# A change to a kernel

A Trainium2 kernel in raw Bass. Each change is traced through the code before it is run; then its result is given, and at the end why.

## The inputs

The reference program's inputs, by name, type and shape:

~~~text
x: float32 [8, 1024, 128]
adj: int32 [8, 1024, 1024]
L0_gnn_W: float32 [256, 128]
L0_gnn_b: float32 [128]
L1_gnn_Wqkv: float32 [384, 128]
L1_gnn_bqkv: float32 [384]
L1_gnn_Wo: float32 [128, 128]
L1_gnn_bo: float32 [128]
L1_gnn_ln1_g: float32 [128]
L1_gnn_ln1_b: float32 [128]
L1_gnn_W1: float32 [512, 128]
L1_gnn_b1: float32 [512]
L1_gnn_W2: float32 [128, 512]
L1_gnn_b2: float32 [128]
L1_gnn_ln2_g: float32 [128]
L1_gnn_ln2_b: float32 [128]
~~~

## The kernel

This version passes the check below. Parts that the changes do not touch are left out, as marked.

~~~python
import concourse.bass as bass
from concourse import mybir
from contextlib import ExitStack
fp32 = mybir.dt.float32
bf16 = mybir.dt.bfloat16
i32 = mybir.dt.int32
ALU = mybir.AluOpType
ACT = mybir.ActivationFunctionType
AX = mybir.AxisListType
B, N, C = 8, 1024, 128
P = 128
T = N // P
HALF = N // 2
TH = T // 2
S = 25
LW = 32
DEST, COUNT = 25, 26
HEADS, D = 8, 16
DFF = 4 * C
FC = DFF // P
EPS = 1e-5
SCALE = 1.0 / D ** 0.5
MASKED = -float(2 ** 100)
GROUP = 4
SPAN = P // GROUP
PAIRS = 2 * T
UNITS = 4
SAFE = (60.0 / SCALE) ** 2
CHUNKS = 8
CW = N // CHUNKS
FINE_SIZES = [6, 8, 10, 12, 18, 25]
SIZES = [8, 12, 16, 20, 25]
Q_PART = [0, 0, 1, 1, 0, 2]
K_PART = [0, 1, 0, 1, 2, 0]
SPLIT = len(Q_PART) * D
SHIFT = 3
MAGIC = float(0x5F3759DF)
CONTEXT_AFTER = {2: 0, 6: 1}
ROWS_AT = {1: 5, 2: 5, 3: 6}
FULL_AT = 49
RANKS_AT = 53
WARM_STATS, WARM_END = 8, 3
NORM_FROM = 12
BARS_FROM = 56
TURN_AT = 57
MASK_EVERY = 4
class Chain:
    def __init__(self, eng, sem):
        self.eng, self.sem, self.n = eng, sem, 0
    def step(self, ins):
        ins.then_inc(self.sem, 1)
        self.n += 1
    def settle(self):
        self.eng.wait_ge(self.sem, self.n)
    def link(self, ins):
        self.step(ins)
        self.settle()
def program(nc, x, adj, L0_W, L0_b, Wqkv, bqkv, Wo, bo, ln1_g, ln1_b, W1, b1, W2, b2, ln2_g, ln2_b, out):
    h_table = nc.dram_tensor("h_table", [N + 1, C], fp32).ap()
    h_rows = nc.dram_tensor("h_rows", [B, N, C], fp32).ap()
    lists = nc.dram_tensor("neighbour_lists", [N, LW], i32).ap()
    pooled = nc.dram_tensor("pooled_rows", [N, C], fp32).ap()
    parts_d = nc.dram_tensor("qk_parts", [3 * 2 * C, N], bf16).ap()
    ctx = ExitStack()
    with ctx:
        def sb(name, shape, dt=fp32):
            return ctx.enter_context(nc.sbuf_tensor(name, shape, dt))
        sem_ids = []
        def sem(name):
            s = ctx.enter_context(nc.semaphore(name))
            sem_ids.append(s.num)
            return s
        identf = sb("identf", [P, P])
        identb = sb("identb", [P, P], bf16)
        negident = sb("negident", [P, P], bf16)
        before = sb("before", [P, P], bf16)
        onesb = sb("onesb", [P, P], bf16)
        ones_row = sb("ones_row", [1, P])
        head_sum = sb("head_sum", [P, HEADS], bf16)
        prio_i = sb("prio_i", [P, N], i32)
        prio = prio_i[:, :].bitcast(fp32)
        node_i = sb("node_i", [P, T], i32)
        level_i = sb("level_i", [P, COUNT], i32)
        level = sb("level", [P, COUNT])
        w_l0 = sb("w_l0", [P, 2, C])
        wqkvT = sb("wqkvT", [P, 3 * C])
        woT = sb("woT", [P, C])
        w1T = sb("w1T", [P, DFF])
        w2T = sb("w2T", [P, FC, C])
        rows = sb("bias_rows", [P, 8, C])
        L0B, BV, BO, G1, B1R, B2, G2, B2R = range(8)
        bqk = sb("bqk", [P, 2])
        b1c = sb("b1c", [P, FC])
        xh = sb("xh", [P, T, C])
        adj_t = sb("adj_t", [P, 2, N], i32)
        adj_m = sb("adj_m", [P, N], i32)
        vals = sb("vals", [P, T, LW])
        lst = sb("lst", [P, T, LW], i32)
        rank_i = sb("rank_i", [P, T], i32)
        onehot = sb("onehot", [P, T, COUNT], bf16)
        above = sb("above", [P, T, COUNT], bf16)
        abovesum = sb("abovesum", [P, COUNT], bf16)
        rprod = sb("rprod", [P, T, COUNT])
        cnt = sb("cnt", [P, T])
        full = sb("full", [P, 1 + T])
        crowded = sb("crowded", [1 + T, 1])
        crowded_i = sb("crowded_i", [1 + T, 1], i32)
        cand = sb("cand", [P, T, CHUNKS * 8])
        left = sb("left", [P, 2, CHUNKS * 8])
        st1 = sb("st1", [P, T, 6]); mv1 = sb("mv1", [P, T, 2]); nw1 = sb("nw1", [P, 5, T])
        st2 = sb("st2", [P, T, 6]); st3 = sb("st3", [P, T, 6])
        mv23 = sb("mv23", [P, 2 * T, 2]); nw23 = sb("nw23", [P, 5, 2 * T])
        mv2, mv3 = mv23[:, 0:T, :], mv23[:, T:2 * T, :]
        nw2, nw3 = nw23[:, :, 0:T], nw23[:, :, T:2 * T]
        lsorted = sb("lsorted", [P, T, LW], i32)
        nb = sb("nb", [P, 2, S, C])
        agg = sb("agg", [P, 2, C])
        x1 = sb("x1", [P, T, C])
        h2 = sb("h2", [P, T, C])
        x1p = sb("x1p", [P, T, C])
        qs = sb("qs", [P, HEADS, N], bf16)
        ks = sb("ks", [P, HEADS, N], bf16)
        va = sb("va", [P, T, HEADS, SPAN])
        m1 = sb("m1", [P, T, N], bf16)
        barred = sb("barred", [P, T, N], bf16)
        ctx_raw = sb("ctx_raw", [P, HALF])
        shr = ctx_raw[0:HEADS * T, 0:P]
        rden = sb("rden", [P, TH, GROUP])
        ctxn = sb("ctxn", [P, T, C])
        shift = sb("shift", [P, HEADS * T])
        shf = sb("shf", [HEADS * T, P])
        shp = sb("shp", [HEADS * T, 3, P], bf16)
        nrm = sb("nrm", [HEADS, 4])
        nflag = sb("nflag", [1, 2])
        nflag_i = sb("nflag_i", [1, 1], i32)
        region = sb("region", [P, 12288])
        def view(at, shape):
            n = 1
            for k in shape:
                n *= k
            v = region[:, at:at + n]
            if len(shape) == 2:
                v = v.rearrange("p (a b) -> p a b", a=shape[0])
            return v
        turned = view(0, [N])
        y2 = view(0, [T, C])
        y = view(1024, [T, C])
        hid = view(2048, [FC, HALF])
        hl = view(4096, [T, C])
        h2T = view(4096, [N])
        sq = region[:, 4096:5120].bitcast(bf16).rearrange("p (a n) -> p a n", a=2)
        hT = view(5120, [N])
        aT = view(6144, [N])
        resid = view(5120, [2, N])
        ag = view(7168, [T, C])
        qkf = view(7168, [2, N])
        parts = region[:, 9216:12288].bitcast(bf16).rearrange("p (j a n) -> p j a n", j=3, a=2)
        keys = view(0, [T, N])
        probs = region[:, 8192:12288].rearrange("p (j a n) -> p j a n", j=4, a=2)
        wstage = region[:, 8192:10240]
        sc = ctx.enter_context(nc.psum_tensor("sc", [P, 4, HALF], fp32))
        cb = ctx.enter_context(nc.psum_tensor("cb", [P, 2, HALF], fp32))
        ax = ctx.enter_context(nc.psum_tensor("ax", [P, 2, HALF], fp32))
        ax0, ax1 = ax[:, 0, :], ax[:, 1, :]
        s_w_in = sem("w_in")
        s_wT_ready = sem("wT_ready")
        s_setup_dve = sem("setup_dve")
        s_zero_out = sem("zero_out")
        s_dve_chain = sem("dve_chain")
        s_x_in = sem("x_in")
        s_rstd1 = sem("rstd1")
        s_h_ready = sem("h_ready")
        s_h_rows_out = sem("h_rows_out")
        s_h_table_out = sem("h_table_out")
        s_adj_in0 = sem("adj_in0")
        s_adj_in1 = sem("adj_in1")
        s_adj_mask_in = sem("adj_mask_in")
        s_adj_used = sem("adj_used")
        s_m1_ready = sem("m1_ready")
        s_full_ready = sem("full_ready")
        s_full_rows = sem("full_rows")
        s_crowded = sem("crowded")
        s_rank_in = sem("rank_in")
        s_rank_counts = sem("rank_counts")
        s_ranks = sem("ranks")
        s_lists_out = sem("lists_out")
        s_lists_in = sem("lists_in")
        s_pool0 = sem("pool0")
        s_pool1 = sem("pool1")
        s_pool2 = sem("pool2")
        s_pool3 = sem("pool3")
        s_pool4 = sem("pool4")
        s_pool5 = sem("pool5")
        s_pool6 = sem("pool6")
        s_pool7 = sem("pool7")
        s_pooled_ready = sem("pooled_ready")
        s_pooled_out0 = sem("pooled_out0")
        s_pooled_out1 = sem("pooled_out1")
        s_nb_used = sem("nb_used")
        s_hl_in = sem("hl_in")
        s_ag_in = sem("ag_in")
        s_x1_in = sem("x1_in")
        s_hT_ready = sem("hT_ready")
        s_hT_sb = sem("hT_sb")
        s_aT_ready = sem("aT_ready")
        s_aT_sb = sem("aT_sb")
        s_lin_ready = sem("lin_ready")
        s_rstd2 = sem("rstd2")
        s_h2_near = sem("h2_near")
        s_h2_far = sem("h2_far")
        s_h2T_ready = sem("h2T_ready")
        s_h2T_sb = sem("h2T_sb")
        s_q_ready = sem("q_ready")
        s_k_ready = sem("k_ready")
        s_v_ready = sem("v_ready")
        s_qk_f = sem("qk_f")
        s_part_ready = sem("part_ready")
        s_mid_ready = sem("mid_ready")
        s_low_ready = sem("low_ready")
        s_parts_out0 = sem("parts_out0")
        s_parts_out1 = sem("parts_out1")
        s_parts_out2 = sem("parts_out2")
        s_qk_in0 = sem("qk_in0")
# ... lines 224 to 263 left out
        s_out_stored = sem("out_stored")
        sem_range = range(min(sem_ids), max(sem_ids) + 1)
        assert len(sem_range) == len(sem_ids)
        def clear_semaphores():
            nc.gpsimd.dma_reset()
            nc.gpsimd.sem_clear(sem_range)
            nc.all_engine_barrier()
        with nc.Block() as block:
            @block.gpsimd
            def _(pool):
# ... lines 274 to 289 left out
                pool.affine_select(out=head_sum[:, :], in_=head_sum[:, :], compare_op=ALU.is_ge, fill=0.0, base=D - 1,
                                   pattern=[[D, HEADS]], channel_multiplier=-1)
                pool.iota(prio_i[:, :], pattern=[[-1, N]], base=N, channel_multiplier=0)
                pool.iota(node_i[:, :], pattern=[[P, T]], base=0, channel_multiplier=1)
                pool.iota(level_i[:, :], pattern=[[1, COUNT]], base=0, channel_multiplier=0).then_inc(s_setup_dve, 1)
            @block.vector
            def _(dve):
                nc.vector.memset(agg[:, 0, :], 0.0)
                nc.vector.memset(lst[:, :, :], 0)
                dve.wait_ge(s_setup_dve, 3)
                nc.vector.tensor_copy(prio, prio_i[:, :])
                nc.vector.tensor_copy(level[:, :], level_i[:, :])
        clear_semaphores()
        def rows_of(t):
            return t[0:N, :].rearrange("(t p) c -> p t c", p=P)
        def moments(ch, src, st, mv, tiles=(0, T), fill=None):
            for h in range(tiles[0] // TH, tiles[1] // TH):
                if fill is not None:
                    fill(h)
                    ch.settle()
                for t in range(h * TH, (h + 1) * TH):
                    ch.step(nc.vector.bn_stats(st[:, t, :], src[:, t, :]))
            ch.settle()
            for t in range(*tiles):
                ch.step(nc.vector.bn_aggr(mv[:, t, :], st[:, t, :]))
            ch.settle()
        def inverse_roots(ch, mv, w, k, done):
            v = mv[:, k, 1]
            ch.step(nc.vector.tensor_scalar(w[:, 0, k], v, EPS, None, ALU.add))
            ch.link(nc.vector.tensor_scalar(w[:, 1, k], v, EPS, 0.5, ALU.add, ALU.mult))
            ch.link(nc.vector.tensor_scalar(w[:, 3, k].bitcast(i32), w[:, 0, k].bitcast(i32), 1, None,
                                            ALU.logical_shift_right))
            ch.link(nc.vector.tensor_scalar(w[:, 2, k].bitcast(i32), w[:, 3, k].bitcast(i32), -1.0, MAGIC,
                                            ALU.mult, ALU.add))
            for _ in range(3):
                ch.link(nc.vector.tensor_tensor(w[:, 3, k], w[:, 2, k], w[:, 2, k], ALU.mult))
                ch.link(nc.vector.tensor_tensor(w[:, 3, k], w[:, 3, k], w[:, 1, k], ALU.mult))
                ch.link(nc.vector.scalar_tensor_tensor(out=w[:, 2, k], in0=w[:, 3, k], scalar=1.5, in1=w[:, 2, k],
                                                       op0=ALU.subtract, op1=ALU.mult))
            ch.step(nc.vector.tensor_scalar(w[:, 4, k], w[:, 2, k], -1.0, None, ALU.mult))
            nc.vector.tensor_tensor(w[:, 3, k], mv[:, k, 0], w[:, 2, k], ALU.mult).then_inc(done, 1)
        def row_stats(ch, src, st, mv, w, done, tiles=(0, T), fill=None):
            moments(ch, src, st, mv, tiles, fill)
            inverse_roots(ch, mv, w, slice(*tiles), done)
        def slot(s, first, pooling, main, post):
            block_ctx = nc.Block()
            block = block_ctx.__enter__()
            OUT = [s_pooled_out0, s_pooled_out1]
            ADJ = [s_adj_in0, s_adj_in1]
            POOL = [s_pool0, s_pool1, s_pool2, s_pool3, s_pool4, s_pool5, s_pool6, s_pool7]
            PARTS_OUT = [s_parts_out0, s_parts_out1, s_parts_out2]
            sizes = SIZES if main else FINE_SIZES
            pieces = [(0, T)] if main else [(0, TH), (TH, T)]
            zbank, hbank = (cb, cb) if main else (sc[:, 0:2, :], sc[:, 2:4, :])
            def hid_bank(i):
                return sc[:, i - 2, :] if main and i in (2, 3) else hbank[:, i % 2, :]
            QK_IN = [s_qk_in0, s_qk_in1]
            QK_LOADS = 2 * len(Q_PART) * 16
            prepare = pooling and not main
            zero_row = first and not pooling
            W_LOADS = 16 * (1 + 3 + 1 + FC + 1 + 8 + 2 + FC)
            @block.sync
            def _(sp):
# ... lines 353 to 367 left out
                def graph(t, b):
                    return t[bass.ds(b, 1), :, :].rearrange("a (t p) c -> p (a t) c", p=P)
# ... lines 370 to 376 left out
                def load_adj(t):
                    if t >= 2:
                        sp.wait_ge(s_adj_used, t - 1)
                    sp.dma_start(adj_t[:, t % 2, :], adj[bass.ds(s + 2, 1), t * P:(t + 1) * P, :].rearrange("a p n -> p (a n)")).then_inc(ADJ[t % 2], 16)
                def load_xh():
                    sp.dma_start(xh[:, :, :], graph(x, s + 2)).then_inc(s_x_in, 16)
                if first and main:
                    load_xh()
# ... lines 385 to 393 left out
                if main:
# ... lines 395 to 411 left out
                    with sp.If(wide > 0):
                        sp.wait_ge(s_gshift_parts, 1)
                        for j in range(3):
                            sp.dma_start(qs[SPLIT + j:SPLIT + j + 1, :, :].rearrange("p h (t n) -> p (h t) n", t=T), shp[:, j, :]).then_inc(s_shift_in, 16)
                if post:
                    for n, (lo, hi) in enumerate(pieces):
                        sp.wait_ge(s_out_ready, n + 1)
                        sp.dma_start(out[bass.ds(s - 1, 1), lo * P:hi * P, :].rearrange("a (t p) c -> p (a t) c", p=P), y2[:, lo:hi, :]).then_inc(s_out_stored, 16)
                if first:
                    for t in range(2, T):
                        load_adj(t)
                    sp.wait_ge(s_h_ready, T)
                    sp.dma_start(graph(h_rows, s + 2), xh[:, :, :]).then_inc(s_h_rows_out, 16)
                    if pooling:
                        sp.wait_ge(s_pooled_ready, T)
                    sp.dma_start(rows_of(h_table), xh[:, :, :]).then_inc(s_h_table_out, 16)
                    sp.wait_ge(s_h_rows_out, 16)
                    sp.wait_ge(s_h_table_out, 16)
                if zero_row:
                    sp.wait_ge(s_zero_out, 16)
                if prepare:
                    sp.wait_ge(s_w_in, W_LOADS)
                if post:
                    sp.wait_ge(s_out_stored, 16 * len(pieces))
            @block.gpsimd
            def _(pool):
                def keep():
                    if post:
                        pool.wait_ge(s_out_ready, 1)
                    pool.wait_ge(s_h2_near, TH)
                    nc.gpsimd.tensor_copy(x1p[:, :, :], x1[:, :, :]).then_inc(s_kept, 1)
# ... lines 443 to 446 left out
                    def send(t):
                        pool.wait_ge(s_pooled_ready, t + 1)
                        pool.indirect_dma_start(out=pooled[:, :], out_offset=bass.IndirectOffsetOnAxis(ap=lsorted[:, t, DEST:DEST + 1], axis=0),
                                                in_=agg[:, t % 2, :], in_offset=None).then_inc(OUT[t % 2], 16)
# ... lines 451 to 454 left out
                        def gather(lo, hi):
                            for k in range(lo, hi):
                                pool.indirect_dma_start(out=nb[:, t % 2, k, :], out_offset=None, in_=h_table[:, :],
                                                        in_offset=bass.IndirectOffsetOnAxis(ap=lsorted[:, t, k:k + 1], axis=0)).then_inc(POOL[t], 16)
# ... lines 459 to 480 left out
            def _(dve):
                ch = Chain(dve, s_dve_chain)
                def add_halves(dst, src, j, ready, used, tiles=(0, T)):
                    for h in range(tiles[0] // TH, tiles[1] // TH):
                        dve.wait_ge(ready, h + 1)
                        ch.step(nc.vector.tensor_tensor(dst[:, h * TH:(h + 1) * TH, :], src[:, h, :].rearrange("p (t c) -> p t c", t=TH),
                                                        rows[:, j:j + 1, :].to_broadcast([P, TH, C]), ALU.add))
                    ch.settle()
                    dve.sem_inc(used, 1)
                def row(j, tiles):
                    return rows[:, j:j + 1, :].to_broadcast([P, tiles[1] - tiles[0], C])
                def scaled(v, g, tiles):
                    for t in range(*tiles):
                        ch.step(nc.vector.tensor_scalar(v[:, t, :], v[:, t, :], nw3[:, 4, t:t + 1], nw3[:, 3, t:t + 1], ALU.mult, ALU.add))
                    ch.settle()
                    k = slice(*tiles)
                    ch.link(nc.vector.tensor_tensor(v[:, k, :], v[:, k, :], row(g, tiles), ALU.mult))
                def residual(n):
                    tiles = pieces[n]
                    def fill(h):
                        dve.wait_ge(s_proj_ready, h + 1)
                        ch.step(nc.vector.scalar_tensor_tensor(out=y[:, h * TH:(h + 1) * TH, :], in0=h2[:, h * TH:(h + 1) * TH, :], scalar=0.0,
                                                               in1=cb[:, h, :].rearrange("p (t c) -> p t c", t=TH), op0=ALU.max, op1=ALU.add))
                    if main:
                        moments(ch, y, st3, mv3, tiles, fill)
                        dve.sem_inc(s_y_filled, 1)
                    else:
                        row_stats(ch, y, st3, mv3, nw3, s_rstd3, tiles, fill)
                        dve.wait_ge(s_rstd3, n + 1)
                def z_rows(n):
                    tiles = pieces[n]
                    k = slice(*tiles)
                    scaled(y, G1, tiles)
                    nc.vector.tensor_tensor(y[:, k, :], y[:, k, :], row(B1R, tiles), ALU.add).then_inc(s_z_ready, 1)
                    dve.wait_ge(s_z_ready, n + 1)
                def finish(n):
                    tiles = pieces[n]
                    k = slice(*tiles)
                    add_halves(y2, ax, B2, s_ffn_ready, s_ffn_used, tiles)
                    ch.link(nc.vector.tensor_tensor(y2[:, k, :], y2[:, k, :], y[:, k, :], ALU.add))
                    row_stats(ch, y2, st3, mv3, nw3, s_rstd4, tiles)
                    dve.wait_ge(s_rstd4, n + 1)
                    scaled(y2, G2, tiles)
                    ch.link(nc.vector.tensor_tensor(y2[:, k, :], y2[:, k, :], row(B2R, tiles), ALU.add))
                    nc.vector.tensor_tensor(y2[:, k, :], y2[:, k, :], x1p[:, k, :], ALU.add).then_inc(s_out_ready, 1)
                def linear():
                    dve.wait_ge(s_x1_in, 16)
                    def fill(h):
                        dve.wait_ge(s_lin_ready, h + 1)
                        v = x1[:, h * TH:(h + 1) * TH, :]
                        ch.step(nc.vector.scalar_tensor_tensor(out=v, in0=sc[:, h, :].rearrange("p (t c) -> p t c", t=TH), scalar=0.0, in1=v,
                                                               op0=ALU.max, op1=ALU.add))
                    moments(ch, x1, st2, mv2, fill=fill)
                def next_h2():
                    dve.wait_ge(s_rstd2, 1)
                    for t in range(TH, T):
                        nc.vector.tensor_scalar(h2[:, t, :], x1[:, t, :], nw2[:, 4, t:t + 1], nw2[:, 3, t:t + 1], ALU.mult, ALU.add).then_inc(s_h2_far, 1)
                def qk_parts():
                    for a in range(2):
                        dve.wait_ge(s_qk_f, 2 * a + 2)
                        nc.vector.tensor_copy(parts[:, 0, a, :], qkf[:, a, :]).then_inc(s_part_ready, 1)
                        dve.wait_ge(s_part_ready, a + 1)
                        ch.link(nc.vector.tensor_tensor(resid[:, a, :], qkf[:, a, :], parts[:, 0, a, :], ALU.subtract))
                        nc.vector.tensor_copy(parts[:, 1, a, :], resid[:, a, :]).then_inc(s_mid_ready, 1)
                        dve.wait_ge(s_mid_ready, a + 1)
                        nc.vector.tensor_tensor(parts[:, 2, a, :], resid[:, a, :], parts[:, 1, a, :], ALU.subtract).then_inc(s_low_ready, 1)
                    bv = rows[:, BV:BV + 1, :].rearrange("p a (h d) -> p a h d", d=D).to_broadcast([P, TH, HEADS, D])
                    for h in range(2):
                        dve.wait_ge(s_v_ready, h + 1)
                        nc.vector.tensor_tensor(va[:, h * TH:(h + 1) * TH, :, 0:D], sc[:, 2 + h, :].rearrange("p (t h d) -> p t h d", t=TH, d=D),
                                                bv, ALU.add).then_inc(s_v_sb, 1)
                def norm_flag():
                    dve.wait_ge(s_norms_ready, 1)
                    ch.link(nc.vector.tensor_reduce(nrm[:, 0:2], sc[0:HEADS, :, :].rearrange("p (a b) n -> p a (b n)", a=2), AX.X, ALU.max))
                    nc.vector.tensor_tensor(nrm[:, 2:3], nrm[:, 0:1], nrm[:, 1:2], ALU.mult).then_inc(s_norms_max, 1)
                    dve.wait_ge(s_norm_row, 1)
                    ch.link(nc.vector.tensor_reduce(nflag[0:1, 0:1], sc[0:1, 0, 0:HEADS], AX.X, ALU.max))
                    nc.vector.tensor_scalar(nflag_i[0:1, 0:1], nflag[0:1, 0:1], SAFE, None, ALU.is_gt).then_inc(s_nflag_ready, 1)
                    dve.wait_ge(s_nflag_ready, 1)
                    return dve.value_load(nflag_i[0:1, 0:1], min_val=0, max_val=1)
                def wide_maxima(wide):
                    with dve.If(wide > 0):
                        for i in range(HEADS * T):
                            dve.wait_ge(s_gscores, i + 1)
                            nc.vector.tensor_reduce(shift[:, i:i + 1], sc[:, 2 * (i % 2):2 * (i % 2) + 2, :].rearrange("p a n -> p (a n)"),
                                                    AX.X, ALU.max).then_inc(s_gmax, 1)
                        dve.wait_ge(s_gmax, HEADS * T)
                        nc.vector.tensor_scalar(shift[:, :], shift[:, :], -1.0, None, ALU.mult).then_inc(s_gshift, 1)
                        dve.wait_ge(s_gshift_row, 1)
                        nc.vector.tensor_copy(shf[:, :], sc[0:HEADS * T, 0, 0:P]).then_inc(s_gshift, 1)
                        dve.wait_ge(s_gshift, 2)
                        nc.vector.tensor_copy(shp[:, 0, :], shf[:, :]).then_inc(s_gshift, 1)
                        dve.wait_ge(s_gshift, 3)
                        nc.vector.tensor_tensor(shr[:, :], shf[:, :], shp[:, 0, :], ALU.subtract).then_inc(s_gshift, 1)
                        dve.wait_ge(s_gshift, 4)
                        nc.vector.tensor_copy(shp[:, 1, :], shr[:, :]).then_inc(s_gshift, 1)
                        dve.wait_ge(s_gshift, 5)
                        nc.vector.tensor_tensor(shp[:, 2, :], shr[:, :], shp[:, 1, :], ALU.subtract).then_inc(s_gshift_parts, 1)
                def list_pair(t0):
                    pair = (t0, t0 + 1)
                    for t in pair:
                        dve.wait_ge(ADJ[t % 2], 16 * (t // 2 + 1))
                        if t == T - 1 and post:
                            dve.wait_ge(s_out_stored, 16)
                        nc.vector.scalar_tensor_tensor(out=keys[:, (t + 1) % T, :], in0=adj_t[:, t % 2, :], scalar=0.0, in1=prio,
                                                       op0=ALU.not_equal, op1=ALU.mult).then_inc(s_adj_used, 1)
                    done = {}
                    for t in pair:
                        dve.wait_ge(s_adj_used, t + 1)
                        for c in range(CHUNKS):
                            ch.step(nc.vector.max(cand[:, t, 8 * c:8 * c + 8], keys[:, (t + 1) % T, c * CW:(c + 1) * CW]))
                        done[t] = ch.n
                    for r in range(4):
                        for t in pair:
                            dve.wait_ge(s_dve_chain, done[t])
                            src = left[:, t % 2, :] if r else cand[:, t, :]
                            ch.step(nc.vector.max(vals[:, t, 8 * r:8 * r + 8], src))
                            done[t] = ch.n
                        if r < 3:
                            for t in pair:
                                dve.wait_ge(s_dve_chain, done[t])
                                src = left[:, t % 2, :] if r else cand[:, t, :]
                                ch.step(nc.vector.match_replace(out=left[:, t % 2, :], in_to_replace=vals[:, t, 8 * r:8 * r + 8], in_values=src, imm_value=0.0))
                                done[t] = ch.n
                    ch.settle()
                def pool_tile(t):
                    if t == 0:
                        dve.wait_ge(s_lists_in, 16)
                    n = dve.value_load(lsorted[0:1, t, COUNT:COUNT + 1], min_val=0, max_val=S)
                    if t >= 2:
                        dve.wait_ge(OUT[t % 2], 16 * (t // 2))
                    for j, m in enumerate(sizes):
                        low = sizes[j - 1] if j else -1
                        with dve.If(n > low):
                            with dve.If(n < (m + 1)):
                                dve.wait_ge(POOL[t], 16 * m)
                                nc.vector.tensor_reduce(agg[:, t % 2, :], nb[:, t % 2, 0:m, :].rearrange("p k c -> p c k"), AX.X, ALU.max).then_inc(s_pooled_ready, 1)
                    dve.wait_ge(s_pooled_ready, t + 1)
                    dve.sem_inc(s_nb_used, 1)
                def find_crowded():
                    eighth = cand[:, :, :].rearrange("p t (c k) -> p t c k", k=8)[:, :, :, 7]
                    ch.link(nc.vector.tensor_reduce(full[:, 1:1 + T], eighth, AX.X, ALU.max))
                    nc.vector.tensor_reduce(full[:, 0:1], full[:, 1:1 + T], AX.X, ALU.max).then_inc(s_full_ready, 1)
                def crowded_tiles():
                    dve.wait_ge(s_full_rows, 1)
                    ch.link(nc.vector.tensor_reduce(crowded[:, :], ax0[0:1 + T, 0:P], AX.X, ALU.max))
                    ch.link(nc.vector.tensor_copy(crowded_i[:, :], crowded[:, :]))
                    any_tile = dve.value_load(crowded_i[0:1, 0:1], min_val=0, max_val=N)
                    with dve.If(any_tile > 0):
                        for t in range(T):
                            again = dve.value_load(crowded_i[1 + t:2 + t, 0:1], min_val=0, max_val=N)
                            key = keys[:, (t + 1) % T, :]
                            with dve.If(again > 0):
                                for r in range(4):
                                    v = vals[:, t, 8 * r:8 * r + 8]
                                    nc.vector.max(v, key).then_inc(s_crowded, 1)
                                    dve.wait_ge(s_crowded, 8 * t + 2 * r + 1)
                                    nc.vector.match_replace(out=key, in_to_replace=v, in_values=key, imm_value=0.0).then_inc(s_crowded, 1)
                                    dve.wait_ge(s_crowded, 8 * t + 2 * r + 2)
                            with dve.If(again < 1):
                                dve.sem_inc(s_crowded, 8)
                def make_lists():
                    ch.link(nc.vector.tensor_scalar(rprod[:, :, 0:S], vals[:, :, 0:S], 0.0, None, ALU.is_gt))
                    ch.link(nc.vector.tensor_reduce(cnt[:, :], rprod[:, :, 0:S], AX.X, ALU.add))
                    levels = level[:, :].rearrange("p (a v) -> p a v", a=1).to_broadcast([P, T, COUNT])
                    counts = cnt[:, :].rearrange("p (t a) -> p t a", a=1).to_broadcast([P, T, COUNT])
                    ch.step(nc.vector.tensor_tensor(above[:, :, :], counts, levels, ALU.is_gt))
                    ch.link(nc.vector.tensor_tensor(onehot[:, :, :], counts, levels, ALU.is_equal))
                    ch.link(nc.vector.tensor_reduce(rprod[:, 0, :], above[:, :, :].rearrange("p t v -> p v t"), AX.X, ALU.add))
                    nc.vector.tensor_copy(abovesum[:, :], rprod[:, 0, :]).then_inc(s_rank_in, 1)
                    ch.step(nc.vector.tensor_scalar(lst[:, :, 0:S], vals[:, :, 0:S], -1.0, float(N), ALU.mult, ALU.add))
                    ch.link(nc.vector.tensor_copy(lst[:, :, DEST:DEST + 1], node_i[:, :].rearrange("p (t a) -> p t a", a=1)))
                    nc.vector.tensor_copy(lst[:, :, COUNT:COUNT + 1], cnt[:, :].rearrange("p (t a) -> p t a", a=1)).then_inc(s_ranks, 1)
                def list_ranks():
                    dve.wait_ge(s_rank_counts, 1)
                    dve.wait_ge(s_rank_in, 1)
                    dve.wait_ge(s_ranks, 1)
                    ch.link(nc.vector.tensor_tensor(rprod[:, :, :], ax1[:, 0:T * COUNT].rearrange("p (t v) -> p t v", t=T), onehot[:, :, :], ALU.mult))
                    ch.link(nc.vector.tensor_reduce(cnt[:, :], rprod[:, :, :], AX.X, ALU.add))
                    nc.vector.tensor_copy(rank_i[:, :], cnt[:, :]).then_inc(s_ranks, 1)
                def context(u):
                    qh, g = divmod(u, 2)
                    dve.wait_ge(s_ctxT_raw, u + 1)
                    c = ax0.rearrange("p (t g d) -> p t g d", t=TH, g=GROUP)
                    ch.link(nc.vector.reciprocal(rden[:, :, :], c[:, :, :, D]))
                    r = rden[:, :, :].rearrange("p t (g a) -> p t g a", a=1).to_broadcast([P, TH, GROUP, D])
                    o = ctxn[:, qh * TH:(qh + 1) * TH, g * GROUP * D:(g + 1) * GROUP * D].rearrange("p t (g d) -> p t g d", d=D)
                    nc.vector.tensor_tensor(o, c[:, :, :, 0:D], r, ALU.mult).then_inc(s_ctxn_ready, 1)
                if prepare:
                    nc.vector.memset(qs[96:128, :, :].rearrange("p h n -> p (h n)").bitcast(i32), 0)
                    nc.vector.memset(ks[96:128, :, :], 1.0)
                    nc.vector.memset(va[:, :, :, :], 1.0)
                    for g in range(3):
                        dve.wait_ge(s_wT_ready, g + 1)
                        if g == 0:
                            nc.vector.tensor_copy(wqkvT[:, :], sc[:, 0, 0:3 * C])
                            nc.vector.tensor_copy(woT[:, :], sc[:, 0, 3 * C:4 * C])
                        elif g == 1:
                            nc.vector.tensor_copy(w1T[:, :], sc[:, 1, :])
                        else:
                            nc.vector.tensor_copy(w2T[:, :, :], sc[:, 2, :].rearrange("p (c o) -> p c o", c=FC))
                def bar_rows(kt):
                    dve.wait_ge(s_bar_counts, kt + 1)
                    nc.vector.scalar_tensor_tensor(out=barred[:, kt, 0:HALF], in0=ax1, scalar=0.5, in1=m1[:, kt, 0:HALF],
                                                   op0=ALU.add, op1=ALU.is_gt).then_inc(s_bar_ready, 1)
                if post and main:
                    residual(0)
                if main:
                    linear()
                    inverse_roots(ch, mv23, nw23, slice(0, 2 * T if post else T), s_rstd2)
                    next_h2()
                if post and main:
                    z_rows(0)
                if main:
                    qk_parts()
                if pooling and main:
                    pool_tile(0)
                if prepare:
                    dve.wait_ge(s_x_in, 16)
                    row_stats(ch, xh, st1, mv1, nw1, s_rstd1)
                if main:
                    wide = norm_flag()
                    wide_maxima(wide)
                if pooling and main:
                    pool_tile(1)
                if post and not main:
                    for n in range(2):
                        residual(n)
                        z_rows(n)
                if post:
                    for n in range(len(pieces)):
                        finish(n)
                if first and main:
                    dve.wait_ge(s_x_in, 16)
                    row_stats(ch, xh, st1, mv1, nw1, s_rstd1)
                if pooling and main:
                    pool_tile(2)
                for t in range(0, T, 2):
                    if first:
                        list_pair(t)
                    if pooling:
                        pool_tile(t // 2 + (3 if main else 0))
                    if main and t in CONTEXT_AFTER:
                        context(CONTEXT_AFTER[t])
# ... lines 725 to 729 left out
                if first and not pooling:
                    dve.wait_ge(s_x_in, 16)
                    row_stats(ch, xh, st1, mv1, nw1, s_rstd1)
                if pooling:
                    for t in range(T if main else TH, T):
                        pool_tile(t)
                if main:
# ... lines 737 to 741 left out
                if main:
                    context(3)
                    with dve.If(wide > 0):
                        nc.vector.memset(qs[96:128, :, :].rearrange("p h n -> p (h n)").bitcast(i32), 0)
            @block.scalar
            def _(act):
                def norm(dst, src, func, w, t, done):
                    nc.scalar.activation(dst[:, t, :], src[:, t, :], func, bias=w[:, 3, t:t + 1], scale=w[:, 4, t:t + 1]).then_inc(done, 1)
                def half_out(dst, src, h, ready, done, func=ACT.Copy):
                    act.wait_ge(ready, h + 1)
                    nc.scalar.activation(dst[:, h * HALF:(h + 1) * HALF], src[:, h, :], func).then_inc(done, 1)
                def halves_out(dst, src, ready, done, func=ACT.Copy):
                    for h in range(2):
                        half_out(dst, src, h, ready, done, func)
                def late_tile(kt):
                    act.wait_ge(s_late_counts, kt + 1)
                    nc.scalar.activation(barred[:, kt, HALF:N], cb[:, kt % 2, :], ACT.Relu, bias=1.0, scale=-1.0).then_inc(s_late_ready, 1)
                def load_mask(t):
                    if t:
                        act.wait_ge(s_m1_ready, t)
                    act.dma_start(adj_m[:, :], adj[bass.ds(s + 1, 1), t * P:(t + 1) * P, :].rearrange("a p n -> p (a n)")).then_inc(s_adj_mask_in, 16)
                def mask_tile(t):
                    act.wait_ge(s_adj_mask_in, 16 * (t + 1))
                    if t == 0 and main:
                        act.wait_ge(s_late_counts, T)
                    nc.scalar.activation(m1[:, t, :], adj_m[:, :], ACT.Relu).then_inc(s_m1_ready, 1)
                def bar_tile(kt):
                    act.wait_ge(s_bar_counts, kt + 1)
                    nc.scalar.activation(barred[:, kt, 0:HALF], ax1, ACT.Relu, bias=1.0, scale=-1.0).then_inc(s_bar_ready, 1)
                def first_norm(t):
                    if t == 0:
                        act.wait_ge(s_rstd1, 1)
                    norm(xh, xh, ACT.Relu, nw1, t, s_h_ready)
                if pooling:
                    load_mask(0)
                if post:
                    act.wait_ge(s_ctxT_ready, 1)
                    nc.scalar.activation(turned[:, HALF:N], sc[:, 1, :], ACT.Copy).then_inc(s_ctxT_sb, 1)
# ... lines 780 to 793 left out
                def hidden(i):
                    h, c = divmod(i, FC)
                    act.wait_ge(s_hid_ready, i + 1)
                    if h == 1:
                        act.wait_ge(s_ffn_ready, 1)
                    nc.scalar.activation(hid[:, c, :], hid_bank(i), ACT.Relu, bias=b1c[:, c:c + 1]).then_inc(s_hid_sb, 1)
                if post and main:
                    halves_out(turned, zbank, s_zT_ready, s_zT_sb)
                def hidden_half(h):
                    if not main:
                        half_out(turned, zbank, h, s_zT_ready, s_zT_sb)
                    for i in range(h * FC, (h + 1) * FC):
                        hidden(i)
                if post:
                    hidden_half(0)
                if main:
                    act.wait_ge(s_qk_f, 4)
                    act.wait_ge(s_v_ready, 2)
                    nc.scalar.activation(sq, qkf, ACT.Square).then_inc(s_sq_ready, 1)
                if post:
                    hidden_half(1)
                if main:
                    for u in range(UNITS):
                        for j in range(PAIRS):
# ... lines 818 to 822 left out
                            if i == TURN_AT + 1:
                                if first:
                                    act.wait_ge(s_rank_in, 1)
                                if post:
                                    act.wait_ge(s_out_stored, 16)
                                act.wait_ge(s_near_turned, 1)
# ... lines 829 to 842 left out
                    nc.scalar.activation(ctx_raw[:, :], cb[:, 1, :], ACT.Copy).then_inc(s_ctx_sb, 1)
                else:
                    if first:
                        for t in range(T):
# ... lines 847 to 855 left out
            def _(pe):
                def keep_warm(bank, n):
                    for _ in range(n):
                        nc.tensor.matmul(bank, onesb[:, :], barred[:, 0, 0:HALF], start=True, stop=True)
                def bias_rows(banks, j):
                    for h in range(2):
                        nc.tensor.matmul(banks[:, h, :], ones_row[:, :], rows[0:1, j:j + 1, :].to_broadcast([1, TH, C]), start=True, stop=False)
                def transposes(dst, src, h, done):
                    for t in range(TH):
                        last = nc.tensor.transpose(dst[:, t * C:(t + 1) * C], src[:, h * TH + t, :], identf[:, :])
                    last.then_inc(done, 1)
                def count_edges(o, half, kt, done):
                    nc.tensor.matmul(o, identb[:, :], m1[:, kt, half * HALF:(half + 1) * HALF], start=True, stop=False)
                    if kt // TH == half:
                        a = kt % TH * P
                        nc.tensor.matmul(o[:, a:a + P], identb[:, :], identb[:, :], start=False, stop=False)
                    for j in range(TH):
                        last = nc.tensor.matmul(o[:, j * P:(j + 1) * P], m1[:, half * TH + j, kt * P:(kt + 1) * P], identb[:, :],
                                                start=False, stop=(j == TH - 1))
                    last.then_inc(done, 1)
                def bar_counts(kt):
                    pe.wait_ge(s_m1_ready, max(kt + 1, TH))
                    if kt:
                        pe.wait_ge(s_bar_ready, kt)
                    elif main and post:
                        pe.wait_ge(s_ffn_used, 1)
                    count_edges(ax1, 0, kt, s_bar_counts)
                def bar_edges(kt):
                    if kt == 0:
                        pe.wait_ge(s_m1_ready, T)
                        if post:
                            pe.wait_ge(s_ffn_used, 1)
                        if first:
                            pe.wait_ge(s_ranks, 2)
                    else:
                        pe.wait_ge(s_bar_ready, kt)
                    for j in range(TH):
# ... lines 893 to 897 left out
                def late_counts(kt):
                    if kt >= 2:
                        pe.wait_ge(s_late_ready, kt - 1)
                    elif post:
                        pe.wait_ge(s_y_filled, 1)
                    count_edges(cb[:, kt % 2, :], 1, kt, s_late_counts)
                def full_rows():
                    pe.wait_ge(s_full_ready, 1)
                    if main:
                        pe.wait_ge(s_ctxn_ready, 2)
                    nc.tensor.transpose(ax0[0:1 + T, 0:P], full[:, :], identf[:, :]).then_inc(s_full_rows, 1)
                def rank_counts():
                    pe.wait_ge(s_rank_in, 1)
                    if not main and pooling:
                        pe.wait_ge(s_bar_ready, T)
                    for t in range(T):
                        o = ax1[:, t * COUNT:(t + 1) * COUNT]
                        nc.tensor.matmul(o, onesb[:, :], abovesum[:, :], start=True, stop=False)
                        for e in range(t):
                            nc.tensor.matmul(o, onesb[:, :], onehot[:, e, :], start=False, stop=False)
                        last = nc.tensor.matmul(o, before[:, :], onehot[:, t, :], start=False, stop=True)
                    last.then_inc(s_rank_counts, 1)
# ... lines 920 to 936 left out
                def contexts(i):
                    u, kt = divmod(i, T)
                    g = u % 2
                    if kt == 0 and u >= 2:
                        pe.wait_ge(s_ctx_sb, u - 1)
                    pe.wait_ge(s_probs_ready, 2 * i + 2)
                    for a in range(GROUP):
                        last = nc.tensor.matmul(cb[SPAN * a:SPAN * (a + 1), u % 2, :], va[:, kt, g * GROUP + a, :],
                                                probs[:, (2 * i + a // 2) % 4, a % 2, :], start=(kt == 0), stop=(kt == T - 1))
                    last.then_inc(s_pv_done, 1)
                def context_rows(u):
                    pe.wait_ge(s_ctx_sb, u + 1)
                    if u:
                        pe.wait_ge(s_ctxn_ready, u)
                    elif post:
                        pe.wait_ge(s_ffn_used, 1)
                    if u == 3:
# ... lines 954 to 959 left out
                def turn_z():
                    pe.wait_ge(s_late_ready, T)
                    pe.wait_ge(s_z_ready, 1)
                    for h in range(2):
                        transposes(zbank[:, h, :], y, h, s_zT_ready)
                def hidden(i):
                    h, c = divmod(i, FC)
                    if i in (0, FC):
                        pe.wait_ge(s_zT_sb, 2 if main else h + 1)
                    if main and i in (2, 3):
                        pe.wait_ge(s_qk_f, 4)
                    elif i >= 2:
                        pe.wait_ge(s_hid_sb, i - 1)
                    nc.tensor.matmul(hid_bank(i), w1T[:, c * P:(c + 1) * P], turned[:, h * HALF:(h + 1) * HALF], start=True, stop=True).then_inc(s_hid_ready, 1)
                def forward(h):
                    pe.wait_ge(s_hid_sb, (h + 1) * FC)
                    if main:
                        pe.wait_ge(s_qk_f, 2)
                    for t in range(TH):
                        for c in range(FC):
                            last = nc.tensor.matmul(ax[:, h, t * C:(t + 1) * C], hid[:, c, t * P:(t + 1) * P], w2T[:, c, :], start=(c == 0), stop=(c == FC - 1))
                    last.then_inc(s_ffn_ready, 1)
# ... lines 982 to 988 left out
                def project():
                    bias_rows(cb, BO)
                    for h in range(2):
                        if h == 1:
                            pe.wait_ge(s_ctxT_sb, 1)
                        for t in range(TH):
                            cols = slice((h * TH + t) * P, (h * TH + t + 1) * P)
                            last = nc.tensor.matmul(cb[:, h, t * C:(t + 1) * C], turned[:, cols], woT[:, :], start=False, stop=(t == TH - 1))
                        last.then_inc(s_proj_ready, 1)
                if post:
                    transposes(sc[:, 1, :], ctxn, 1, s_ctxT_ready)
                    project()
                if main:
# ... lines 1002 to 1026 left out
                    for h in range(2):
                        nc.tensor.matmul(sc[:, h, :], wqkvT[:, C:2 * C], h2T[:, h * HALF:(h + 1) * HALF], start=True, stop=True).then_inc(s_k_ready, 1)
                    if post:
                        turn_z()
                    for h in range(2):
# ... lines 1032 to 1034 left out
                        last.then_inc(s_v_ready, 1)
                if post:
                    if not main:
                        pe.wait_ge(s_z_ready, 1)
# ... lines 1039 to 1042 left out
                if main:
# ... lines 1044 to 1048 left out
                    last.then_inc(s_norms_ready, 1)
                if post and not main:
                    pe.wait_ge(s_z_ready, 2)
                    transposes(zbank[:, 1, :], y, 1, s_zT_ready)
                if post:
                    for i in range(FC, 2 * FC):
                        hidden(i)
                if main:
                    pe.wait_ge(s_norms_max, 1)
                    nc.tensor.transpose(sc[0:1, 0, 0:HEADS], nrm[:, 2:3], identf[0:HEADS, 0:HEADS]).then_inc(s_norm_row, 1)
                if post:
                    forward(1)
                if main:
# ... lines 1062 to 1103 left out
                    keep_warm(ax1, WARM_END)
                else:
                    if pooling:
                        for kt in range(T):
# ... lines 1108 to 1121 left out
_INS = ['x', 'adj', 'L0_gnn_W', 'L0_gnn_b', 'L1_gnn_Wqkv', 'L1_gnn_bqkv', 'L1_gnn_Wo', 'L1_gnn_bo', 'L1_gnn_ln1_g', 'L1_gnn_ln1_b',
        'L1_gnn_W1', 'L1_gnn_b1', 'L1_gnn_W2', 'L1_gnn_b2', 'L1_gnn_ln2_g', 'L1_gnn_ln2_b']
_OUTS = [((B, N, C), 'float32')]
def kernel(**inputs):
    import numpy as _np
    import concourse.bacc as _bacc
    from concourse import mybir as _mybir
    from concourse.bass_utils import run_bass_kernel_spmd as _run
    nc = _bacc.Bacc("TRN2", target_bir_lowering=False, num_devices=1)
    arrays, args = {}, []
    for name in _INS:
        a = _np.ascontiguousarray(inputs[name])
        arrays[f"in_{name}_dram"] = a
        args.append(nc.dram_tensor(f"in_{name}_dram", a.shape, _mybir.dt.from_np(a.dtype), kind="ExternalInput").ap())
    for i, (shape, dtype) in enumerate(_OUTS):
        dt = _mybir.dt.from_np(_np.dtype(dtype))
        args.append(nc.dram_tensor(f"out_{i}_dram", shape, dt, kind="ExternalOutput").ap())
    program(nc, *args)
# ... lines 1140 to 1142 left out
~~~

## The check

Each version is built for the chip and then run in the instruction-level simulator with its race detector on. The run must end, and the outputs must be finite and agree with the reference within bounds. A version can fail by a data race, a semaphore race, a deadlock, NaN or inf, wrong values, a read of memory that it has not written, or a refusal by the build. The simulator fills memory that was never written with NaN and refuses most reads of bytes that still belong to an earlier tile.

## Change 1, to the kernel above

~~~diff
--- before.py
+++ after.py
@@ -3,6 +3,7 @@
 from contextlib import ExitStack
 fp32 = mybir.dt.float32
 bf16 = mybir.dt.bfloat16
+fp16 = mybir.dt.float16
 i32 = mybir.dt.int32
 ALU = mybir.AluOpType
 ACT = mybir.ActivationFunctionType
@@ -77,8 +78,9 @@
         onesb = sb("onesb", [P, P], bf16)
         ones_row = sb("ones_row", [1, P])
         head_sum = sb("head_sum", [P, HEADS], bf16)
-        prio_i = sb("prio_i", [P, N], i32)
-        prio = prio_i[:, :].bitcast(fp32)
+        region = sb("region", [P, 12288])
+        prio_i = region[:, 0:1024].bitcast(i32)
+        prio = sb("prio", [P, N], fp16)[:, :]
         node_i = sb("node_i", [P, T], i32)
         level_i = sb("level_i", [P, COUNT], i32)
         level = sb("level", [P, COUNT])
@@ -91,10 +93,10 @@
         L0B, BV, BO, G1, B1R, B2, G2, B2R = range(8)
         bqk = sb("bqk", [P, 2])
         b1c = sb("b1c", [P, FC])
-        xh = sb("xh", [P, T, C])
+        xh = view(9000, [T, C]) if 0 else sb("xh", [P, T, C])
         adj_t = sb("adj_t", [P, 2, N], i32)
         adj_m = sb("adj_m", [P, N], i32)
-        vals = sb("vals", [P, T, LW])
+        vals = sb("vals", [P, T, LW], fp16)
         lst = sb("lst", [P, T, LW], i32)
         rank_i = sb("rank_i", [P, T], i32)
         onehot = sb("onehot", [P, T, COUNT], bf16)
@@ -105,8 +107,8 @@
         full = sb("full", [P, 1 + T])
         crowded = sb("crowded", [1 + T, 1])
         crowded_i = sb("crowded_i", [1 + T, 1], i32)
-        cand = sb("cand", [P, T, CHUNKS * 8])
-        left = sb("left", [P, 2, CHUNKS * 8])
+        cand = sb("cand", [P, T, CHUNKS * 8], fp16)
+        left = sb("left", [P, 2, CHUNKS * 8], fp16)
         st1 = sb("st1", [P, T, 6]); mv1 = sb("mv1", [P, T, 2]); nw1 = sb("nw1", [P, 5, T])
         st2 = sb("st2", [P, T, 6]); st3 = sb("st3", [P, T, 6])
         mv23 = sb("mv23", [P, 2 * T, 2]); nw23 = sb("nw23", [P, 5, 2 * T])
@@ -133,7 +135,6 @@
         nrm = sb("nrm", [HEADS, 4])
         nflag = sb("nflag", [1, 2])
         nflag_i = sb("nflag_i", [1, 1], i32)
-        region = sb("region", [P, 12288])
         def view(at, shape):
             n = 1
             for k in shape:
@@ -155,7 +156,7 @@
         ag = view(7168, [T, C])
         qkf = view(7168, [2, N])
         parts = region[:, 9216:12288].bitcast(bf16).rearrange("p (j a n) -> p j a n", j=3, a=2)
-        keys = view(0, [T, N])
+        keys = region[:, 0:4096].bitcast(fp16).rearrange("p (a b) -> p a b", a=T)
         probs = region[:, 8192:12288].rearrange("p (j a n) -> p j a n", j=4, a=2)
         wstage = region[:, 8192:10240]
         sc = ctx.enter_context(nc.psum_tensor("sc", [P, 4, HALF], fp32))
~~~

### Trace

1. Hunks in order.
 - Name `fp16` added.
 - `region` is allocated earlier; `prio_i` becomes `region[:, 0:1024].bitcast(i32)`; `prio` becomes its own [128, 1024] fp16 tensor.
 - `xh` gets a conditional with `if 0`.
 - `vals`, `cand` and `left` become fp16.
 - The old `region` allocation is removed.
 - `keys` becomes `region[:, 0:4096].bitcast(fp16)` shaped [P, 8, 1024], instead of `view(0, [T, N])` over fp32 words 0 to 8191.
 No semaphore, wait or PSUM bank is altered.

2. Names and the `xh` line. `view` is defined later in the function, so evaluating it there would raise an error. The condition is `0`, so Python takes the `sb("xh", ...)` arm and never reaches `view`. `region` exists before `prio_i` slices it, and every later view uses the same name. SBUF use shrinks, so no sum is needed.

3. `prio_i` inside `region`. Writer: `pool.iota(prio_i[:, :], ...)` in the setup block. Reader: `nc.vector.tensor_copy(prio, prio_i[:, :])` after `dve.wait_ge(s_setup_dve, 3)`; the increment is on the last iota. Is anything else writing words 0 to 1023 at that time? The printed setup lines touch no other view of `region`, and part of the setup is left out. After the block, `clear_semaphores()` runs `nc.all_engine_barrier()`, so slot work on `region` comes after the copy. The copy is now out of place and casts i32 to fp16.

4. Precision. The priorities are N - n, from 1024 down to 1. fp16 has 11 significant bits, so integers to 2048 are exact. `keys` holds 0 or a priority, and `max` and `match_replace` only move those values or put in 0.0. `lst` is computed as `vals * -1 + 1024`, and the Trainium skill's page on VectorE gives fp32 internal compute, so 0 to 1023 come out exact. `full` stays fp32. No wrong value follows from the dtype.

5. Operand legality. All of these are SBUF operands on VectorE. Offsets such as `8 * r` fp16 elements are 16-byte multiples, so element alignment holds. The Trainium skill does not say that max or match_replace refuses 2-byte data. `in_to_replace`, `in_values` and the output are all fp16 together, so no mixed compare arises.

6. Size of `keys`: 8 × 1024 × 2 bytes = 16384 bytes = 4096 fp32 words. The shape fits. Each slot k now occupies fp32 words 512k to 512k + 511, where it used to occupy 1024k to 1024k + 1023.

7. The placement against other views, with `keys[:, (t + 1) % T, :]`:
 - before: t=0 at words 1024–2047 (`y`), t=1 at 2048–3071 (`hid`), ..., t=7 at 0–1023 (`y2`, `turned`).
 - after: t=0 at slot 1, words 512–1023; t=1 at slot 2, 1024–1535; t=3 at slot 4, 2048–2559; t=6 at slot 7, 3584–4095; t=7 at slot 0, 0–511.
 `y2 = view(0, [T, C])` covers words 0–1023, with its tiles 4 to 7 at 512–1023. So the trip t=0 now writes over half of `y2`, which formerly only the trip t=7 did.

8. Who still uses `y2` when t=0 runs? With `post` and `main`, `pieces = [(0, T)]`. `finish(0)` ends with the add into `y2` and `.then_inc(s_out_ready, 1)`. SP then does `sp.wait_ge(s_out_ready, n + 1)` and issues the DMA of `y2[:, 0:8, :]` to `out`, with `.then_inc(s_out_stored, 16)`. That DMA reads words 0–1023.
 The guard on the DVE side is `if t == T - 1 and post: dve.wait_ge(s_out_stored, 16)`. It fires only for t=7. For t=0 the single wait is `dve.wait_ge(ADJ[0], 16)`.

9. Does something between `finish` and `list_pair(0)` order them anyway? The DVE program runs `finish`, then `row_stats(ch, xh, ...)` behind `s_x_in`, then `pool_tile(2)`, which waits on `POOL[2]` and `OUT[0]`, then `list_pair(0)`. `s_x_in` comes from `load_xh()`, issued at the start of SP's program. `POOL` and `OUT` come from gathers and scatters on the Pool queue. The only printed Pool wait tied to the output is `pool.wait_ge(s_out_ready, 1)` in `keep`, which is the producer's signal, not the store's completion. `ADJ[0]` is a DMA of `adj`. Even where an SP DMA is issued after the store, the Trainium skill's DMA page says that DMAs on one queue do not order each other's completion, and only the full completion semaphore counts. The load of tile 0 is in left-out lines, but no wait on it stands for `s_out_stored`.
 ScalarE's `act.wait_ge(s_out_stored, 16)` sits at `TURN_AT + 1` = 58, and DVE has no wait before t=0 that could follow from it: `context(0)` comes only after t=2.
 SP's own printed wait on `s_out_stored` is the last line of its program. Nothing orders the store's read of words 512–1023 before the DVE write of `keys` slot 1.

10. Does a slot with `first`, `main` and `post` together occur? The loop that calls `slot` is not printed. The guard `t == T - 1 and post` inside a function called only under `if first`, and `if first: ... if post:` in ScalarE's main loop, are written for such a slot, and 8 graphs with offsets s+2, s+1, s and s-1 give a steady state in which all of them are live.

11. The remaining overlaps. Slots 2 and 3 on `y` are DVE's own data after `finish`; PE's transposes of `y` precede `s_zT_ready`, which feeds the hidden layer and `s_ffn_ready`, which `finish` awaited. Slots 4 to 7 on `hid` are read by PE in `forward`, whose last increment is the same `s_ffn_ready`. `turned` was read by the hidden matmuls, also earlier. The later write of `turned` is behind `s_rank_in`, after the lists are picked. Leaving words 4096–8191 only removes conflicts.

12. Weighing. Dtypes, names and sizes hold. The one fault is the DVE write of `keys` tile 0 into `y2` words 512–1023 while the output DMA may still read them, the wait having remained at t=7. Wrong output rows could result, but the unordered pair itself is what the race detector meets first. The forecast is a data race.

Verdict before the run: it fails with a data race (chance of passing: 5 in 100).

### Result

The version failed with a data race.

~~~text
RaceCondition: Single-core race (core 0)
WRITE(region) without proper synchronization with prior op READ(region) that updates out_stored to 16, but this WRITE only waited on out_stored >= 0. The prior op is SDMA packets on HWDGE queue of SP (qSPDynamicHW) engines 0,1,2,3,4,5,6,7,8,9,10,11,12,13,14,15 (#130 on engine 0).
Prior Instruction I-6899 :  SP DMACopy out=[dt.float32@out_0_dram_set:R[SP_tmp_6897][[128, 128], [16384, 8], [1, 128]], R64[SP_bcreg1_lo:SP_bcreg1_hi]] in=[dt.float32@region_set:[[12288, 128], [128, 8], [1, 128]], R64[SP_bcreg1_lo:SP_bcreg1_hi]] queue=qSPDynamicHW mode=Copy oob_is_err=True cce_op=AluOpType.bypass single_packet=False ant_dge_precooked=True  update:S[out_stored]+=16
Current Instruction I-8389 : DVE TensorScalarPtr wait:S[adj_in0]>=16 out=[dt.float16@region_set+1024:[[24576, 128], [1, 1024]]] in=[dt.int32@adj_t_set:[[2048, 128], [1, 1024]], 0, dt.float16@prio_set:[[1024, 128], [1, 1024]]] op0=AluOpType.not_equal reverse0=False op1=AluOpType.mult reverse1=False apply_transpose=False is_tensor_scalar_addr=False is_scalar_tensor_tensor=True is_tensor_tensor_scan=False negate_second_output=False  update:S[adj_used]++1
  Fil
~~~

## Trying a fix

Steps 7 to 9 found it: I-8389, the DVE write at fp16 offset 1024 of `region`, is `keys` tile 0 at words 512–1023, while I-6899, the SP store, still reads `y2`. The write waits on `adj_in0` only, so `out_stored` stands at 0. The packed view must leave `y2`.

~~~diff
--- before.py
+++ after.py
@@ -157,5 +157,5 @@
         qkf = view(7168, [2, N])
         parts = region[:, 9216:12288].bitcast(bf16).rearrange("p (j a n) -> p j a n", j=3, a=2)
-        keys = region[:, 0:4096].bitcast(fp16).rearrange("p (a b) -> p a b", a=T)
+        keys = region[:, 1024:5120].bitcast(fp16).rearrange("p (a b) -> p a b", a=T)
         probs = region[:, 8192:12288].rearrange("p (j a n) -> p j a n", j=4, a=2)
         wstage = region[:, 8192:10240]
~~~

With the view at words 1024–5119, tile 0 falls on 1536–2047, tile 6 on 4608–5119 and tile 7 on 1024–1535, so none touches `y2`. Each word is first written no earlier in the trips than in the passing kernel, whose `keys` covered 0–8191. The view ends before `hT`, no space is added and no wait changes. The remaining risk is a later fault of the fp16 path that the race hid, which seems small because earlier slots had already built lists. Chance of passing: 91 in 100.

The patched version passed the check.

The run confirms that moving the view cures the race; the patched version was not run on a chip. Nothing is given up, and the wait at `t == T - 1` now orders nothing that `keys` needs. "must leave `y2`" is too strong: a wait before tile 0 is another way. "`out_stored` stands at 0" misreads `out_stored >= 0`, the count waited for. The forecast's earlier slots rest on the unprinted loop.

## Why change 1 failed

Before the change only t=7, in slot 0, met `y2`, and the guard `if t == T - 1 and post` made it wait for the store. Slot 1 was `y`, words 1024–2047.

The deciding rule: a DVE write over a DMA's source needs a wait, direct or through a chain, that shows the DMA has finished reading. The store's full completion increment shows it, and the write of tile 0 waits on nothing that does. A chip has the same unordered pair and could store keys as output rows of tiles 4 to 7; whether its timing ever does so is not run.

The trace in hindsight. Steps 7 and 8 decided it and hold, and so does step 9's conclusion. One reason in step 9 is too broad: within one ring a later packet's write does come after an earlier packet's read, so a load issued after the store and spread over the same rings could show that the store has finished reading. It does not help tile 0, because the lines left out of SP's program, where its load stands, all come before the store. Step 10 rested on an inference about the unprinted loop that calls `slot`; the message settles that the store and the `keys` write do meet. Step 11's claim about the later write of `turned` rests on left-out lines. The patched version leaves the fp16 dtypes and the `prio_i` placement of steps 3 to 5 unchanged, so they pass in the simulator; on a chip they are not run.

To carry over. When the tile size or the offset of a buffer that shares memory with other views changes, recompute which tile index lands on each view. Where a tile now lands on a view that may still be in use, move the buffer clear of it or wait before that tile's write.
